# A change to a kernel

A Trainium2 kernel in raw Bass. Each change is traced through the code before it is run; then its result is given, and at the end why.

## The inputs

From the reference program:

~~~python
kernel_name = 'mk_adj_preln_d4_adj_r2_356be4'
~~~

The reference program's inputs, by name, type and shape:

~~~text
x: float32 [2048, 512]
adj: float32 [2048, 2048]
L0_gnn_W_seq: float32 [512, 512]
L0_gnn_a1: float32 [32]
L0_gnn_a2: float32 [32]
L0_gnn_W_out: float32 [512, 512]
L0_gnn_b_out: float32 [512]
L1_gnn_W: float32 [8, 512, 64]
L1_gnn_a1: float32 [8, 64]
L1_gnn_a2: float32 [8, 64]
L1_gnn_W1: float32 [256, 512]
L1_gnn_b1: float32 [256]
L1_gnn_W2: float32 [128, 256]
L1_gnn_b2: float32 [128]
L1_gnn_W3: float32 [256, 128]
L1_gnn_b3: float32 [256]
L1_gnn_W4: float32 [512, 256]
L1_gnn_b4: float32 [512]
L2_gnn_adj_scaling_factor: float32 []
L2_gnn_weight: float32 [512, 512]
L2_gnn_wgt_alpha: float32 []
L2_gnn_act_alpha: float32 []
L2_gnn_act_alpha2: float32 []
~~~

## The kernel

This version passes the check below. Parts that the changes do not touch are left out, as marked.

~~~python
from contextlib import ExitStack, contextmanager
import numpy as np
import concourse.bass as bass
from concourse import mybir
ALU = mybir.AluOpType
ACT = mybir.ActivationFunctionType
AXX = mybir.AxisListType.X
dt = mybir.dt
F32, F16, BF16, U8, I8, I32, FP8 = dt.float32, dt.float16, dt.bfloat16, dt.uint8, dt.int8, dt.int32, dt.float8e4
ds = bass.ds
P = 128
N, D = 2048, 512
NT = N // P
KT = D // P
CH = 4
NC = NT // CH
# ... lines 17 to 60 left out
def prepare(nc, k):
    H = k.heads[0]
    with ExitStack() as ctx:
# ... lines 64 to 68 left out
        av = sb("av0", [P, 2, D], F32)
        prod = [k.V[:, NT - KT * (j + 1):NT - KT * j, :] for j in range(2)]
# ... lines 71 to 78 left out
        x_in = [sem(f"x_in{c}") for c in range(NC)]
        consts, setup, cleared, wl_in, sc_in = (sem(f"s_{n}") for n in ("consts", "setup", "cleared", "wl_in", "sc_in"))
        ab_made, a_turned, a_taken, a8_made = (sem(f"s_{n}") for n in ("ab_made", "adj_turned", "adj_taken", "a8_made"))
        multiplied, folded = sem("s_multiplied"), sem("s_folded")
# ... lines 83 to 88 left out
        def _(sp):
            def tokens(c):
                sp.dma_start(k.X[:, CH * c:CH * c + CH, :], k.x[CW * c:CW * c + CW, :].rearrange("(t p) n -> p t n", p=P)).then_inc(x_in[c], 16)
            tokens(0)
            sp.dma_start(w[:], k.w[0].rearrange("(k p) n -> p k n", p=P)).then_inc(wl_in, 16)
            for j in range(2):
                sp.dma_start(av[:, j, :], k.a[0][j].unsqueeze(0).to_broadcast([P, D])).then_inc(wl_in, 16)
# ... lines 96 to 99 left out
            for i, ap in enumerate((k.s_adj, k.s_wgt, k.s_act, k.s_act2)):
                sp.dma_start(k.scal[:, i:i + 1], ap.unsqueeze(0).to_broadcast([P, 1])).then_inc(sc_in, 16)
            with sp.Fori(1, NC) as c:
                for s in range(CH):
                    sp.wait_ge(ab_made, 4 * c + (s - 3))
                    sp.wait_ge(a8_made, 4 * c + (s - 3))
                    sp.dma_start(stage[s][:], k.adj[ds(512 * c + 128 * s, P), :]).then_inc(adj_in[s], 16)
            sp.wait_ge(sc_in, 64)
        @block.gpsimd
        def _(pool):
# ... lines 110 to 117 left out
            pool.tensor_tensor(prod[1], w[:], av[:, 1, :].unsqueeze(1).to_broadcast([P, KT, D]), ALU.mult).then_inc(multiplied, 1)
# ... lines 119 to 127 left out
        def _(dve):
            def statistics(t):
                dve.wait_ge(x_in[t // CH], 16)
                dve.bn_stats(k.bn6[:, t, :], k.X[:, t, :]).then_inc(stats, 1)
# ... lines 132 to 155 left out
            dve.tensor_tensor(prod[0], w[:], av[:, 0, :].unsqueeze(1).to_broadcast([P, KT, D]), ALU.mult).then_inc(folded, 1)
# ... lines 157 to 159 left out
            fold(dve, k, 0, 0, prod[0]).then_inc(folded, 1)
            for_pe(0)
            dve.wait_ge(multiplied, 1)
            fold(dve, k, 0, 1, prod[1]).then_inc(folded, 1)
# ... lines 164 to 180 left out
            dve.tensor_scalar(k.ecol[:, NT:2 * NT], k.ecol[:, 0:NT], -1.0, 1.0, ALU.mult, ALU.add)
        @block.scalar
        def _(act):
# ... lines 184 to 188 left out
            def normed(t):
# ... lines 190 to 193 left out
                act.activation(h[t % 2][:], k.X[:, t, :], ACT.Relu, bias=k.nmr[:, t:t + 1], scale=k.rstd[:, t:t + 1]).then_inc(h_made, 1)
# ... lines 195 to 255 left out
def chunk_norm(dve, k, c, stats, stats_in, did, sd_made, scale=None):
# ... lines 257 to 259 left out
    for t in range(CH * c, CH * c + CH):
        last = dve.bn_aggr(k.mv[:, t, :], k.bn6[:, t, :])
    last.then_inc(stats_in, 1)
    dve.wait_ge(stats_in, c + 1)
    did(dve.tensor_scalar(k.rv[:, cs], k.mv[:, cs, 1], EPS, None, ALU.add))
# ... lines 265 to 270 left out
def fold(dve, k, i, j, prod):
    H = k.heads[i]
    for f in range(KT):
        last = dve.tensor_reduce(k.wab[:, i, f, 32 * j:32 * j + H], prod[:, f, :].rearrange("p (h d) -> p h d", h=H), AXX, ALU.add)
    return last
def ln_finish(k, act, dve, s_var, s_sd, did=None):
# ... lines 277 to 280 left out
    dve.tensor_scalar(k.rv[:], k.mv[:, :, 1], EPS, None, ALU.add).then_inc(s_var, 1)
# ... lines 282 to 285 left out
def newton(dve, did, r, v, tmp):
    did(dve.tensor_tensor(tmp, r, r, ALU.mult))
    did(dve.tensor_tensor(tmp, tmp, v, ALU.mult))
    did(dve.tensor_scalar(tmp, tmp, -0.5, 1.5, ALU.mult, ALU.add))
    did(dve.tensor_tensor(r, r, tmp, ALU.mult))
LN_STEPS = 6
def project(nc, k, i):
    H = k.heads[i]
    with ExitStack() as ctx:
        sb, pb, sem = scope(nc, ctx)
        w = k.w1
# ... lines 297 to 318 left out
        def _(sp):
            def both(c, s):
                sp.dma_start(S8[s][:], k.a8_dram[ds(CW * c + P * s, P), :]).then_inc(s8_in[s], 16)
                sp.dma_start(AT[s][:], k.at8_dram[:, ds(CH * c + s, 1), :].rearrange("p t n -> p (t n)")).then_inc(s8_in[s], 16)
            for s in range(CH):
                both(0, s)
            with sp.Fori(0, NC - 1) as c:
                for s in range(CH):
                    sp.wait_ge(s8_diag, 4 * c + (s + 1))
                    sp.dma_start(k.s8_dram[ds(CW * c + P * s, P), :], S8[s][:]).then_inc(s8_out[s], 16)
# ... lines 329 to 338 left out
        def _(act):
            v_taken.fill(act)
            def norm_to(t, b):
# ... lines 342 to 344 left out
                act.activation(h[b][:], k.X[:, ds(t, 1), :].rearrange("p t n -> p (t n)"), ACT.Relu,
                               bias=k.nmr[:, ds(t, 1)], scale=k.rstd[:, ds(t, 1)]).then_inc(h_ready, 1)
            def values(t, b):
                act.wait_ge(v_ready, t + 1)
                act.activation(k.V[:, ds(t, 1), :].rearrange("p t n -> p (t n)"), psV[b][:], ACT.Copy).then_inc(v_taken.sem, 1)
            def degrees(t, s):
# ... lines 351 to 357 left out
                act.activation(k.deg[:, ds(t, 1)], dsum[:], ACT.Copy).then_inc(deg_moved, 1)
# ... lines 359 to 372 left out
        def _(dve):
# ... lines 374 to 377 left out
            def symmetric(c, s):
                t = 4 * c + s
                a = S8[s][:].bitcast(FP8)
                b = S8[s][:, ds(t * P, P)].bitcast(FP8)
                dve.wait_ge(s8_in[s], 32 * c + 32)
                dve.tensor_tensor(a, a, AT[s][:].bitcast(FP8), ALU.add, saturate=False).then_inc(s8_sum, 1)
                dve.wait_ge(s8_sum, t + 1)
                dve.tensor_tensor(b, b, I4[:], ALU.add, saturate=False).then_inc(s8_diag, 1)
            def chunk(c, b):
# ... lines 387 to 397 left out
                dve.tensor_reduce(hs[:, ds(c, 1), :].rearrange("p c k -> p (c k)"), hT[b][:], AXX, ALU.add).then_inc(s_ms, 1)
                dve.wait_ge(r_ready, c + 1)
                dve.tensor_copy(k.arow[0:H, ds(CW * c, CW)], psR[b][0:H, :])
                dve.tensor_copy(k.brow[0:H, ds(CW * c, CW)], psR[b][32:32 + H, :]).then_inc(r_taken.sem, 1)
# ... lines 402 to 404 left out
            dve.tensor_tensor(hs[:, 0:2, :], hs[:, 0:2, :], hs[:, 2:4, :], ALU.add).then_inc(s_ms, 1)
            dve.wait_ge(s_ms, NC + 1)
            dve.tensor_tensor(hs[:, 0, :], hs[:, 0, :], hs[:, 1, :], ALU.add).then_inc(s_ms, 1)
# ... lines 408 to 444 left out
def factors(nc, k, i):
    H = k.heads[i]
    POOL_TILES = 5
    with ExitStack() as ctx:
# ... lines 449 to 455 left out
        if i == 0:
# ... lines 457 to 460 left out
            AT, E = k.AT8[:].bitcast(I32), empty[:].bitcast(I32).unsqueeze(1)
# ... lines 462 to 467 left out
        def _(dve):
# ... lines 469 to 482 left out
            did(dve.tensor_tensor(tb[:], psB[:], mxb[:].to_broadcast([P, NT, H]), ALU.subtract))
            did(dve.tensor_tensor(t0[:], psA[:], mxb[:].to_broadcast([P, NT, H]), ALU.add))
# ... lines 485 to 490 left out
            if i == 0:
# ... lines 492 to 497 left out
                dve.tensor_tensor(AT[:, 0:n], AT[:, 0:n], E.to_broadcast([P, n, N // 4]), ALU.bitwise_or)
        @block.gpsimd
        def _(pool):
            if i == 0:
# ... lines 502 to 504 left out
                pool.tensor_tensor(AT[:, NT - n:NT], AT[:, NT - n:NT], E.to_broadcast([P, n, N // 4]), ALU.add)
# ... lines 506 to 529 left out
def attend(nc, k, i):
# ... lines 531 to 540 left out
    with ExitStack() as ctx:
# ... lines 542 to 574 left out
        def _(sp):
            def load(n, j, head):
# ... lines 577 to 579 left out
                sp.dma_start(abc[u][:], k.a_dram[ds(head, 1), u * HW:(u + 1) * HW].to_broadcast([P, HW])).then_inc(a_in[u], 16)
# ... lines 581 to 586 left out
        def _(act):
# ... lines 588 to 598 left out
            def step(n, j, h, head):
                u = j % U
                for g in range(G):
                    if running(n):
# ... lines 603 to 607 left out
                        for jt in range(g * GT + on_dve[g], (g + 1) * GT):
                            last = act.activation(neg[u][:, jt, :].bitcast(I8), abc[u][:], ACT.Sign,
                                                  bias=k.bc[:, 0, jt, ds(head, 1)])
# ... lines 611 to 621 left out
        def _(dve):
# ... lines 623 to 629 left out
            def step(n, j, h, head):
# ... lines 631 to 645 left out
                if running(n):
                    for g in range(G + 2):
                        if g == 0:
                            dve.wait_ge(a_in[u], 16 * head + 16)
                        if g < G:
                            if started(n, U):
                                group_free(dve, n, g)
                            for jt in range(g * GT, g * GT + on_dve[g]):
                                last = dve.tensor_scalar(neg[u][:, jt, :], abc[u][:], k.bc[:, 1, jt, ds(head, 1)], EDGE,
# ... lines 655 to 666 left out
                if running(n, 2) and not k.merge_on_pool[i]:
                    out_ps.over(dve, G * (n - 2) + G - 1)
                    r = raw[u][:].rearrange("p t s l w -> p (t s) l w")
                    dve.scalar_tensor_tensor(r[:, :, 0, :], r[:, :, 1, :], 1.0 / LO, r[:, :, 0, :], ALU.mult,
                                             ALU.add).then_inc(merged, 1)
# ... lines 672 to 679 left out
        def _(pool):
            def scale(h):
                if started(h, 1):
                    pool.wait_ge(v_lo, h)
                for s in range(2):
                    col = k.cc[:, s, :, ds(h, 1)]
                    pool.tensor_tensor(vf[:, :, s, 0:DH], k.V[:, :, ds(h * DH, DH)], col.to_broadcast([P, NT, DH]), ALU.mult)
# ... lines 687 to 691 left out
            def step(n, j, h, head):
                u = j % U
                v = 1 - u
                if running(n, 3):
                    prev = head - 1 - v
                    r = raw[v]
                    if k.merge_on_pool[i]:
# ... lines 699 to 703 left out
                        pool.tensor_tensor(q[:, :, 0, :], q[:, :, 0, :], q[:, :, 1, :], ALU.add).then_inc(merged, 1)
                    pool.wait_ge(merged, n - 2)
                    for s in range(2):
                        last = pool.tensor_tensor(r[:, :, s, 0, :], r[:, :, s, 0, :],
                                                  k.rc[:, s, v * IT:(v + 1) * IT, ds(prev, 1)].to_broadcast([P, IT, W]), ALU.mult)
                    last.then_inc(scaled, 1)
                    pool.wait_ge(scaled, n - 2)
                    pool.tensor_tensor(tot[:], r[:, :, 0, 0, :], r[:, :, 1, 0, :], ALU.add).then_inc(summed, 1)
                if u == 1 and running(n) and h:
                    rest(head + 1, 1 - j // 2)
                for g in k.on_pool[i]:
                    if running(n):
# ... lines 716 to 718 left out
                        pool.tensor_tensor(pos[u][:].bitcast(I32)[:, q:q + GT],
                                           k.AT8[:].bitcast(I32)[:, sl, u * HW // 4:(u + 1) * HW // 4],
                                           neg[u][:].bitcast(I32)[:, sl], ALU.add).then_inc(pos_pool, 1)
                if running(n, 3):
                    pool.wait_ge(inverted, n - 2)
                    pool.tensor_tensor(k.V[:, v * IT:(v + 1) * IT, ds((head - 1 - v) * DH, DH)], tot[:, :, 0:DH],
                                       inv[:].to_broadcast([P, IT, DH]), ALU.mult).then_inc(stored, 1)
# ... lines 726 to 743 left out
                            g = c // GT
                            if t == 0 and c % GT == 0:
                                pe.wait_ge(cut, G * n + g + 1)
                                for done, groups in ((pos_dve, k.comp_dve[i]), (pos_pool, k.on_pool[i])):
                                    if g in groups:
                                        pe.wait_ge(done, len(groups) * n + groups.index(g) + 1)
                                passed(pe, pe_passed)
                            whole = g not in cg
                            if whole:
                                m = k.AT8[:, c, u * HW + t * P:u * HW + (t + 1) * P]
                            else:
                                m = pos[u][:, cg.index(g) * GT + c % GT, t * P:(t + 1) * P]
                            pe.matmul(ps[:, t, 0:2 * W], m.bitcast(FP8), pair[b][:, c, 0].rearrange("p l w -> p (l w)"),
                                      start=(c == 0), stop=(c == NT - 1), skip_group_check=True)
                            width = 2 if whole else 1
                            last = pe.matmul(ps[:, t, 2 * W * (2 - width):4 * W], neg[u][:, c, t * P:(t + 1) * P].bitcast(FP8),
                                             pair[b][:, c, S - width:S].rearrange("p s l w -> p (s l w)"),
                                             start=False, stop=(c == NT - 1), skip_group_check=True)
                            if t == IT - 1 and c % GT == GT - 1 and g < G - 1:
                                last.then_inc(group_used, 1)
                        if t % 2:
                            last.then_inc(rows_done, 1)
def run(eng, step, H):
    for n in range(4):
        step(n, n, True, n // 2)
    with every(eng, 2, H - 2, 2) as h0:
        for j in range(4):
            step(2 * h0 + j, j, True, h0 + j // 2)
    for n in range(2 * H - 4, 2 * H + 3):
        step(n, n % 4, n // 2 + 1 < H, n // 2)
def finish0(nc, k):
    with ExitStack() as ctx:
        sb, pb, sem = scope(nc, ctx)
        w = sb("wout", [P, KT, D], F32)
        bias = sb("bout", [P, D], F32)
        o = [sb(f"o0_{s}", [P, D], F32) for s in range(2)]
        oT = [sb(f"o0T_{s}", [P, KT, P], F32) for s in range(2)]
        z = [sb(f"z0_{s}", [P, D], F32) for s in range(2)]
        e = [sb(f"e0_{s}", [P, D], F32) for s in range(2)]
        psT = [pb(f"o_psT{s}", [P, KT, P]) for s in range(2)]
        psO = [pb(f"o_psO{s}", [P, D]) for s in range(2)]
        w_in, x_out = sem("o_w_in"), sem("o_x_out")
        x_in = [sem(f"o_x_in{c}") for c in range(NC)]
        o_copied, t_done, p_done, z_made, m_made, x_made, st_made = (
            sem(f"o_{n}") for n in ("copied", "turned", "product", "z", "m", "x", "stats"))
        r_made = sem("o_r")
        av = sb("av1", [P, 2, D], F32)
        prod = [sb(f"prod1_{j}", [P, KT, D], F32) for j in range(2)]
        w1_in, multiplied, stats_in, ln, sd_made = (sem(f"o_{n}") for n in ("w1_in", "multiplied", "stats_in", "ln", "sd"))
        wt = sb("wt", [P, KT, D], F32)
        sq = sb("wt_squares", [P, KT * D], BF16)
        st = sb("wstat", [P, 8], F32)
        psW = pb("w_ps", [P, 2])
        w2_in, wsum, wsq, wtot, wsteps, wroot = (sem(n) for n in ("w2_in", "w_sums", "w_squares", "w_totals", "w_steps", "w_root"))
        wflat = wt[:].rearrange("p k n -> p (k n)")
        oT_taken, e_taken = Ring(sem("o_T_taken"), 2), Ring(sem("o_e_taken"), 2)
        block = ctx.enter_context(nc.Block())
        @block.sync
        def _(sp):
            sp.dma_start(w[:], k.w_out.rearrange("(k p) n -> p k n", p=P)).then_inc(w_in, 16)
            sp.dma_start(bias[:], k.b_out.unsqueeze(0).to_broadcast([P, D])).then_inc(w_in, 16)
            for c in range(NC):
                sp.dma_start(k.X[:, CH * c:CH * c + CH, :], k.x[CW * c:CW * c + CW, :].rearrange("(t p) n -> p t n", p=P)).then_inc(x_in[c], 16)
            sp.dma_start(k.w1[:], k.w[1].rearrange("(k p) n -> p k n", p=P)).then_inc(w1_in, 16)
            for j in range(2):
                sp.dma_start(av[:, j, :], k.a[1][j].unsqueeze(0).to_broadcast([P, D])).then_inc(w1_in, 16)
            sp.dma_start(wt[:], k.w2.rearrange("(k p) n -> p k n", p=P)).then_inc(w2_in, 16)
            with sp.Fori(0, NC) as c:
                sp.wait_ge(x_made, 4 * c + 4)
                sp.dma_start(k.x1_dram[ds(CW * c, CW), :].rearrange("(t p) n -> p t n", p=P),
                             k.X[:, ds(4 * c, 4), :]).then_inc(x_out, 16)
            sp.wait_ge(x_out, 16 * NC)
        @block.gpsimd
        def _(pool):
            def tile(c, s, first):
                t = 4 * c + s
                if not (first and s < 2):
                    pool.wait_ge(t_done, t - 1)
                pool.tensor_copy(o[s % 2][:], k.V[:, ds(t, 1), :].rearrange("p t n -> p (t n)")).then_inc(o_copied, 1)
            for s in range(CH):
# ... lines 824 to 832 stand in the diff
        def _(pe):
            pe.wait_ge(w_in, 32)
            def turn(c, s):
                t = 4 * c + s
                pe.wait_ge(o_copied, t + 1)
                oT_taken.free(pe, t)
                for f in range(KT):
                    last = pe.transpose(psT[s % 2][:, f, :], o[s % 2][:, f * P:(f + 1) * P], k.ident[:])
                last.then_inc(t_done, 1)
            def product(c, s):
                t = 4 * c + s
                oT_taken.over(pe, t)
                z_free(pe, c, s)
                for f in range(KT):
                    last = pe.matmul(psO[s % 2][:], oT[s % 2][:, f, :], w[:, f, :], start=(f == 0), stop=(f == KT - 1))
                last.then_inc(p_done, 1)
            def z_free(pe, c, s):
                if 4 * c + s >= 2:
                    pe.wait_ge(z_made, 4 * c + (s - 1))
            def chunk(c):
                turn(c, 0)
                for s in range(CH):
                    if s + 1 < CH:
                        turn(c, s + 1)
                    product(c, s)
            for c in range(NC):
                chunk(c)
                if c in (0, 1):
                    pe.wait_ge(wsum if c == 0 else wsq, 1)
                    pe.matmul(psW[:, c:c + 1], k.ones[:], st[:, 2 * c:2 * c + 1], start=True, stop=True).then_inc(wtot, 1)
        @block.scalar
        def _(act):
            oT_taken.fill(act)
            e_taken.fill(act)
            def expo(t):
                s = t % CH
                act.wait_ge(m_made, t + 1)
                act.activation(e[s % 2][:], e[s % 2][:], ACT.Exp).then_inc(e_taken.sem, 1)
            def chunk(c, first):
                for s in range(CH):
                    t = 4 * c + s
                    act.wait_ge(t_done, t + 1)
                    if not (first and s < 2):
                        act.wait_ge(p_done, t - 1)
                    act.activation(oT[s % 2][:], psT[s % 2][:], ACT.Copy).then_inc(oT_taken.sem, 1)
                    if t >= 2:
                        expo(t - 2)
                    if c and s == 3:
                        root(c - 1)
                    if (c, s) == (1, 3):
                        act.wait_ge(wsteps, 2)
                        act.activation(sq[:], wflat, ACT.Square, accum_out=st[:, 2:3]).then_inc(wsq, 1)
                    if (c, s) == (2, 2):
                        act.wait_ge(wsteps, 3)
                        act.activation(st[:, 4:5], st[:, 3:4], ACT.Sqrt).then_inc(wroot, 1)
            def root(c):
                cs = slice(CH * c, CH * c + CH)
                act.wait_ge(ln, CHUNK_LN * c + 1)
                act.activation(k.sd[:, cs], k.rv[:, cs], ACT.Sqrt).then_inc(sd_made, 1)
            for c in range(NC):
                chunk(c, c == 0)
            for t in range(NT - 2, NT):
                expo(t)
            root(NC - 1)
# ... lines 897 to 920 stand in the diff
            def weight_centred():
                dve.wait_ge(wtot, 1)
                quantise(dve.tensor_scalar(st[:, 1:2], psW[:, 0:1], 1.0 / (D * D), None, ALU.mult))
                quantise(dve.tensor_scalar(wflat, wflat, st[:, 1:2], None, ALU.subtract))
            def weight_variance():
                dve.wait_ge(wtot, 2)
                quantise(dve.tensor_scalar(st[:, 3:4], psW[:, 1:2], 1.0 / (D * D - 1), None, ALU.mult))
            def weight_scaled():
                dve.wait_ge(wroot, 1)
                quantise(dve.reciprocal(st[:, 5:6], st[:, 4:5]))
                quantise(dve.reciprocal(st[:, 6:7], k.scal[:, 1:2]))
                quantise(dve.tensor_scalar(wflat, wflat, st[:, 5:6], st[:, 6:7], ALU.mult, ALU.mult))
                quantise(dve.tensor_scalar(wflat, wflat, 1.0, -1.0, ALU.min, ALU.max))
            def weight_rounded():
                quantise(dve.tensor_scalar(wflat, wflat, 7.0, MAGIC, ALU.mult, ALU.add))
                quantise(dve.tensor_scalar(k.wq[:].rearrange("p k n -> p (k n)"), wflat, -MAGIC, None, ALU.add))
            weight = {(0, 1): weight_sum, (1, 0): weight_centred, (2, 0): weight_variance,
# ... lines 938 to 951 stand in the diff
    for t in range(NT):
        dve.bn_aggr(k.mv[:, t, :], k.bn6[:, t, :])
def finish1(nc, k):
    with ExitStack() as ctx:
        sb, pb, sem = scope(nc, ctx)
        w1 = sb("m_w1", [P, 4, 256], F32)
        w2 = sb("w2", [P, 2, P], F32)
        w3 = sb("w3", [P, 256], F32)
        w4 = sb("w4", [P, 2, D], F32)
        b1, b2, b3 = sb("b1", [P, 2], F32), sb("b2", [P, 1], F32), sb("b3", [P, 2], F32)
        b4 = sb("b4", [P, D], F32)
        st = [sb(f"m_st{s}", [P, D], F32) for s in range(2)]
        e = [sb(f"m_e{s}", [P, D], F32) for s in range(2)]
        en = [sb(f"m_en{s}", [P, D], F32) for s in range(2)]
        eT = [sb(f"m_eT{b}", [P, KT, CW], F32) for b in range(2)]
        o1 = sb("m_o1", [P, 2, CW], F32)
        o2 = sb("m_o2", [P, CW], F32)
        o3 = sb("m_o3", [P, 2, CW], F32)
        z = sb("m_z", [P, D], F32)
        psT = [pb(f"m_psT{s}", [P, KT, P]) for s in range(2)]
        psM = [pb(f"m_psM{s}", [P, CW]) for s in range(2)]
        psO = [pb(f"m_psO{s}", [P, D]) for s in range(CH)]
        w_in, x_in, st_made, x_made = sem("m_w_in"), sem("m_x_in"), sem("m_stats"), sem("m_x")
        steps, e_made, en_made, t_done = sem("m_steps"), sem("m_exp"), sem("m_enc"), sem("m_turned")
        layer, relu, p_done, z_made = sem("m_layer"), sem("m_relu"), sem("m_product"), sem("m_z")
        eT_made, at8_in = sem("m_eT_made"), sem("m_at8_in")
        block = ctx.enter_context(nc.Block())
        RELUS = 5
        STEPS = 3
        @block.sync
        def _(sp):
            for dst, src in ((w1[:], k.m_w1.rearrange("(k p) n -> p k n", p=P)), (w2[:], k.m_w2.rearrange("(k p) n -> p k n", p=P)),
                             (w3[:], k.m_w3), (w4[:], k.m_w4.rearrange("(k p) n -> p k n", p=P)), (b1[:], k.m_b1),
                             (b2[:], k.m_b2), (b3[:], k.m_b3), (b4[:], k.m_b4.unsqueeze(0).to_broadcast([P, D]))):
                sp.dma_start(dst, src).then_inc(w_in, 16)
            sp.dma_start(k.X[:], k.x1_dram[:].rearrange("(t p) n -> p t n", p=P)).then_inc(x_in, 16)
            sp.dma_start(k.AT8[:], k.at8_dram).then_inc(at8_in, 16)
            sp.wait_ge(at8_in, 16)
        @block.vector
        def _(dve):
            def exponent(t):
                did = Chain(dve, steps, STEPS * t)
                a, q = st[t % 2][:], e[t % 2][:]
                if t >= 2:
                    dve.wait_ge(en_made, t - 1)
                did(dve.tensor_scalar(a, k.V[:, t, :], k.ecol[:, NT + t:NT + t + 1], None, ALU.mult))
                did(dve.scalar_tensor_tensor(a, k.meanV[:], k.ecol[:, t:t + 1], a, ALU.mult, ALU.add))
                did(dve.tensor_scalar(q, a, 0.0, None, ALU.min))
            def encode(t):
                dve.wait_ge(e_made, t + 1)
                if t >= 2:
                    dve.wait_ge(t_done, t - 1)
                dve.scalar_tensor_tensor(en[t % 2][:], st[t % 2][:], 0.0, e[t % 2][:], ALU.max, ALU.add).then_inc(en_made, 1)
            def out(t):
                x = k.X[:, t, :]
                dve.wait_ge(p_done, t + 1)
                dve.tensor_tensor(z[:], psO[t % CH][:], b4[:], ALU.add).then_inc(z_made, 1)
                dve.wait_ge(z_made, t + 1)
                dve.tensor_tensor(x, x, z[:], ALU.add).then_inc(x_made, 1)
                dve.wait_ge(x_made, t + 1)
                dve.bn_stats(k.bn6[:, t, :], x).then_inc(st_made, 1)
            for c in range(NC + 2):
                if c == 2:
                    dve.wait_ge(w_in, 128)
                    dve.wait_ge(x_in, 16)
                for s in range(CH + 1):
                    t = CH * c + s
                    if c < NC and s < CH:
                        exponent(t)
                    if c < NC and s:
                        encode(t - 1)
                    if c >= 2 and s:
                        out(t - 1 - 2 * CH)
            aggregate(dve, k, st_made)
        @block.scalar
        def _(act):
            def expo(t):
                act.wait_ge(steps, STEPS * (t + 1))
                act.activation(e[t % 2][:], e[t % 2][:], ACT.Exp).then_inc(e_made, 1)
            def turned(t):
                s = t % CH
                act.wait_ge(t_done, t + 1)
                act.activation(eT[t // CH % 2][:, :, s * P:(s + 1) * P], psT[s % 2][:], ACT.Copy, bias=-1.0).then_inc(eT_made, 1)
            def relus(c, rs):
                for r in rs:
                    dst, bias = ((o1[:, 0, :], b1[:, 0:1]), (o1[:, 1, :], b1[:, 1:2]), (o2[:], b2[:]),
                                 (o3[:, 0, :], b3[:, 0:1]), (o3[:, 1, :], b3[:, 1:2]))[r]
                    act.wait_ge(layer, RELUS * c + r + 1)
                    act.activation(dst, psM[(r + 1) % 2][:] if r > 1 else psM[r][:], ACT.Relu, bias=bias).then_inc(relu, 1)
# ... lines 1041 to 1058 left out
        def _(pe):
# ... lines 1060 to 1071 left out
            for c in range(NC):
# ... lines 1073 to 1075 left out
                for r in range(2):
                    for f in range(4):
                        last = pe.matmul(psM[r][:], w1[:, f, r * P:(r + 1) * P], eT[c % 2][:, f, :], start=(f == 0), stop=(f == 3))
# ... lines 1079 to 1090 left out
                for s in range(CH):
                    t = CH * c + s
                    if c:
                        pe.wait_ge(z_made, t - 3)
                    for f in range(2):
                        last = pe.matmul(psO[s][:], o3[:, f, s * P:(s + 1) * P], w4[:, f, :], start=(f == 0), stop=(f == 1))
                    last.then_inc(p_done, 1)
                turn(CH * c + CH + 3)
def support(nc, k):
    AHEAD = 2
    with ExitStack() as ctx:
# ... lines 1102 to 1123 left out
        def _(dve):
# ... lines 1125 to 1135 left out
            def integer(t, s):
# ... lines 1137 to 1139 left out
                dve.tensor_scalar(xq[s][:], h[s][:], -MAGIC, None, ALU.add).then_inc(x_ready, 1)
            def quantise(t, s):
# ... lines 1142 to 1145 left out
                did(dve.tensor_scalar(a, a, 15.0, MAGIC, ALU.mult, ALU.add))
                dve.tensor_scalar(k.Q[:, ds(t, 1), :].rearrange("p t n -> p (t n)"), a, -MAGIC, None, ALU.add).then_inc(q_made, 1)
# ... lines 1148 to 1161 left out
        def _(pool):
            def chunk(c):
                for s in range(CH):
# ... lines 1165 to 1167 left out
                    pool.tensor_scalar(h[s][:], h[s][:], 15.0, MAGIC, ALU.mult, ALU.add).then_inc(h_rounded, 1)
            chunks(pool, chunk)
        @block.scalar
        def _(act):
            ln_finish(k, act, None, s_var, s_sd)
            act.wait_ge(s_ln, LN_STEPS)
            def norm(t, s):
# ... lines 1175 to 1177 left out
                act.activation(h[s][:], k.X[:, ds(t, 1), :].rearrange("p t n -> p (t n)"), ACT.Relu,
                               bias=k.nmr[:, ds(t, 1)], scale=k.rstd[:, ds(t, 1)]).then_inc(h_ready, 1)
# ... lines 1180 to 1226 left out
def propagate(nc, k):
    with ExitStack() as ctx:
# ... lines 1229 to 1238 left out
        names = ("deg_steps", "col", "prod", "stats", "ln", "sd", "z", "zhi", "zlo", "taken")
        deg_steps, c_made, p_done, stats, ln, sd_made, z_made, z_hi, z_lo, taken = (sem(f"l_{n}") for n in names)
# ... lines 1241 to 1244 left out
        def _(sp):
            for q in range(4):
                sp.dma_start(S8[:, 4 * q:4 * q + 4, :], k.s8_dram[q * CW:(q + 1) * CW, :].rearrange("(t p) n -> p t n", p=P)).then_inc(a_in[q], 16)
            with sp.Fori(0, NT) as t:
                sp.wait_ge(taken, 2 * NT + t + 1)
                sp.dma_start(k.out[ds(P * t, P), :], k.X[:, ds(t, 1), :].rearrange("p t n -> p (t n)")).then_inc(s_out, 16)
            sp.wait_ge(s_out, 16 * NT)
        def flat(x, t):
            return x[:, ds(t, 1)].rearrange("p t n -> p (t n)")
        @block.gpsimd
        def _(pool):
            def columns(r, t, s, src, first):
                if not (first and s < 2):
                    pool.wait_ge(p_done, NT * r + t - 1)
                pool.tensor_copy(col[s % 2][:].bitcast(I32), src[:].bitcast(I32)[:, :, ds(t * 32, 32)]).then_inc(c_made, 1)
# ... lines 1260 to 1297 left out
        def _(act):
            act.wait_ge(deg_steps, 2)
            act.activation(dt_[:], dinv[:], ACT.Sqrt).then_inc(root, 1)
            for c in range(NC):
# ... lines 1302 to 1305 left out
                for s in range(CH):
# ... lines 1307 to 1309 left out
                    act.activation(zf[s][:], k.X[:, t, :], ACT.Relu, bias=k.nmr[:, t:t + 1], scale=k.rstd[:, t:t + 1]).then_inc(z_made, 1)
                    act.activation(Z[:, t, 0, :], k.X[:, t, :], ACT.Relu, bias=k.nmr[:, t:t + 1], scale=k.rstd[:, t:t + 1]).then_inc(z_hi, 1)
            with every(act, 0, NT, 2) as t:
                for s in range(2):
                    act.wait_ge(taken, NT + t + (s + 1))
                    act.activation(Y[:, ds(t + s, 1), 0, :].rearrange("p t n -> p (t n)"), zf[s][:], ACT.Copy).then_inc(z_hi, 1)
        @block.vector
        def _(dve):
# ... lines 1318 to 1330 left out
            def residual(t):
                dve.wait_ge(p_done, t + 1)
                dve.scalar_tensor_tensor(k.X[:, t, :], ps[:, t % 8, :], k.scal[:, 7:8], k.X[:, t, :], ALU.mult, ALU.add).then_inc(taken, 1)
                dve.wait_ge(taken, t + 1)
                dve.bn_stats(k.bn6[:, t, :], k.X[:, t, :]).then_inc(stats, 1)
            def norm(c):
                chunk_norm(dve, k, c, stats, stats_in, Chain(dve, ln, LNS * c), sd_made, dm[:, CH * c:CH * c + CH])
            def low(c):
                for t in range(CH * c, CH * c + CH):
                    dve.wait_ge(z_made, t + 1)
# ... lines 1341 to 1349 left out
            with every(dve, 0, NT, 2) as t:
                for s in range(2):
                    dve.wait_ge(p_done, NT + t + (s + 1))
                    dve.tensor_scalar(zf[s][:], ps[:, 4 * s, :], fac[:, ds(t + s, 1)], None, ALU.mult).then_inc(taken, 1)
                    dve.wait_ge(z_hi, NT + t + (s + 1))
                    dve.tensor_tensor(Y[:, ds(t + s, 1), 1, :].rearrange("p t n -> p (t n)"), zf[s][:],
                                      Y[:, ds(t + s, 1), 0, :].rearrange("p t n -> p (t n)"), ALU.subtract).then_inc(z_lo, 1)
            with every(dve, 0, NT, 2) as t:
                for s in range(2):
                    x = flat(k.X, t + s)
                    dve.wait_ge(p_done, 2 * NT + t + (s + 1))
                    dve.scalar_tensor_tensor(x, ps[:, 4 * s, :], 0.5 / YS, x, ALU.mult, ALU.add).then_inc(taken, 1)
# ... lines 1362 to 1365 left out
def program(nc, args, out):
# ... lines 1367 to 1387 left out
    with ExitStack() as ctx:
# ... lines 1389 to 1398 left out
        k.bn6 = sb("bn6", [P, NT, 6], F32)
# ... lines 1400 to 1406 left out
        for i in range(2):
            with ExitStack() as rows:
                sr = scope(nc, rows)[0]
                k.X = sr(f"X_{i}", [P, NT, D], F32)
# ... lines 1411 to 1413 left out
                else:
                    with ExitStack() as weight:
                        k.w1 = scope(nc, weight)[0]("w1", [P, KT, D], F32)
# ... lines 1417 to 1421 left out
        k.X = sb("X_2", [P, NT, D], F32)
# ... lines 1423 to 1451 left out
~~~

## The check

Each version is built for the chip and then run in the instruction-level simulator with its race detector on. The run must end, and the outputs must be finite and agree with the reference within bounds. A version can fail by a data race, a semaphore race, a deadlock, NaN or inf, wrong values, a read of memory that it has not written, or a refusal by the build. The simulator fills memory that was never written with NaN and refuses most reads of bytes that still belong to an earlier tile.

## Change 1, to the kernel above

~~~diff
--- before.py
+++ after.py
@@ -824,9 +824,10 @@
                 tile(0, s, True)
             pool.wait_ge(w1_in, 48)
             for j in range(2):
-                pool.tensor_tensor(prod[j][:], k.w1[:], av[:, j, :].unsqueeze(1).to_broadcast([P, KT, D]), ALU.mult).then_inc(multiplied, 1)
                 for s in range(CH):
                     tile(j + 1, s, False)
+                    last = pool.tensor_tensor(prod[j][:, s, :], k.w1[:, s, :], av[:, j, :], ALU.mult)
+                last.then_inc(multiplied, 1)
             for s in range(CH):
                 tile(3, s, False)
         @block.tensor
@@ -897,24 +898,27 @@
         @block.vector
         def _(dve):
             dve.wait_ge(w_in, 32)
-            def tile(c, s, first):
-                t = 4 * c + s
-                x = k.X[:, ds(t, 1), :].rearrange("p t n -> p (t n)")
+            def exponent(t):
+                b = t % 2
                 dve.wait_ge(p_done, t + 1)
-                dve.tensor_tensor(z[s % 2][:], psO[s % 2][:], bias[:], ALU.add).then_inc(z_made, 1)
+                if t >= 2:
+                    dve.wait_ge(x_made, t - 1)
+                dve.tensor_tensor(z[b][:], psO[b][:], bias[:], ALU.add).then_inc(z_made, 1)
                 dve.wait_ge(z_made, t + 1)
-                dve.tensor_scalar(e[s % 2][:], z[s % 2][:], 0.0, None, ALU.min).then_inc(m_made, 1)
+                dve.tensor_scalar(e[b][:], z[b][:], 0.0, None, ALU.min).then_inc(m_made, 1)
+            def tile(t):
+                b = t % 2
                 e_taken.over(dve, t)
-                dve.scalar_tensor_tensor(z[s % 2][:], z[s % 2][:], 0.0, e[s % 2][:], ALU.max, ALU.add).then_inc(r_made, 1)
+                dve.scalar_tensor_tensor(z[b][:], z[b][:], 0.0, e[b][:], ALU.max, ALU.add).then_inc(r_made, 1)
                 dve.wait_ge(r_made, t + 1)
-                if s == 0:
-                    dve.wait_ge(x_in[c], 16)
-                dve.scalar_tensor_tensor(x, z[s % 2][:], -1.0, x, ALU.add, ALU.add).then_inc(x_made, 1)
+                dve.wait_ge(x_in[t // CH], 16)
+                dve.scalar_tensor_tensor(k.X[:, t, :], z[b][:], -1.0, k.X[:, t, :], ALU.add, ALU.add).then_inc(x_made, 1)
                 dve.wait_ge(x_made, t + 1)
-                dve.bn_stats(k.bn6[:, ds(t, 1), :].rearrange("p t n -> p (t n)"), x).then_inc(st_made, 1)
+                dve.bn_stats(k.bn6[:, t, :], k.X[:, t, :]).then_inc(st_made, 1)
             def norm(c):
                 chunk_norm(dve, k, c, st_made, stats_in, Chain(dve, ln, CHUNK_LN * c), sd_made)
             quantise = Chain(dve, wsteps)
+            exponent(0)
             def weight_sum():
                 dve.wait_ge(w2_in, 16)
                 dve.tensor_reduce(st[:, 0:1], wflat, AXX, ALU.add).then_inc(wsum, 1)
@@ -938,14 +942,16 @@
                       (2, 3): weight_scaled, (3, 0): weight_rounded}
             for c in range(NC):
                 for s in range(CH):
-                    tile(c, s, c == 0)
-                    if c and s == 1:
+                    if CH * c + s + 1 < NT:
+                        exponent(CH * c + s + 1)
+                    tile(CH * c + s)
+                    if c and s == 0:
                         norm(c - 1)
                     if (c, s) in weight:
                         weight[c, s]()
-                if c < 2:
-                    dve.wait_ge(multiplied, c + 1)
-                    fold(dve, k, 1, c, prod[c])
+                if c >= 2:
+                    dve.wait_ge(multiplied, c - 1)
+                    fold(dve, k, 1, c - 2, prod[c - 2])
             norm(NC - 1)
 def aggregate(dve, k, st_made):
     dve.wait_ge(st_made, NT)
~~~

### Trace

1. The hunks in order.
- Hunk 1, GpSimd in `finish0`: each whole product `prod[j]` becomes four slices `prod[j][:, s, :]`, one after each `tile(j + 1, s, False)`; `multiplied` rides on the fourth slice.
- Hunk 2, VectorE: `tile` is split into `exponent(t)` (psO, z, e, `p_done`, `x_made`, `z_made`, `m_made`) and `tile(t)` (`e_taken`, `r_made`, `x_in`, `x_made`, `st_made`); `exponent(0)` comes before the loop.
- Hunk 3, VectorE loop: `exponent(t+1)` precedes `tile(t)`; `norm(c - 1)` moves from s == 1 to s == 0; the folds move from c = 0, 1 to c = 2, 3.

2. Hunk 1 operands. KT = 512/128 = 4 = CH, so s = 0..3 covers every slice of `prod[j]`, shape [128, 4, 512]. The three operands are [128, 512] fp32 in SBUF, legal on GpSimd. `k.w1` and `av` arrive by three DMAs on `w1_in`, and `pool.wait_ge(w1_in, 48)` stands before the loop. No buffer is added.

3. Does the one increment cover four slices? The Trainium skill, GPSIMD Engine Reference, says each core takes its own 16 partitions of every instruction and moves on once its share is done, and that an instruction completes when all eight cores have read and written. Each core therefore handles slices 0 to 2 before slice 3. The slices are disjoint from each other and from `o`. `multiplied` reaches 1 after tile 7 and 2 after tile 11; the folds wait for c - 1 = 1 at c = 2 and 2 at c = 3, reading `prod[0]` and `prod[1]`. The counts agree.

4. A wait the new loop must be tested against. ScalarE runs `expo(t - 2)` after the copy of `oT` for tile t. The old VectorE tile(t) needs `e_taken.over(dve, t)`, that is expo(t) if `over` meant count t+1. Then expo(t) follows ScalarE step t+2, whose `act.wait_ge(p_done, t - 1)` gives p_done >= t+1, product(t), and `t_done >= t+3`, turn(t+2). TensorE order in a chunk: turn0, turn1, product0, turn2, product1, turn3, product2, product3, then the next chunk's turn4, turn5, product4. `Ring` and `Chain` are left out; `fill`, `free` and `over` are read from their use: `over(eng, t)` stands before the reader of item t.

5. First trips of the new order. VectorE: exponent(0), exponent(1), tile(0), exponent(2), tile(1), exponent(3), tile(2), exponent(4), tile(3).
- exponent(0): product0 needs ScalarE step 0 only.
- exponent(1): product1 needs step 1; `z_free` is idle for t < 2.
- tile(0): expo(0) follows step 2, which needs turn2 and p_done >= 1, both issued before product1. It runs.
- exponent(2): p_done >= 3, product2 needs step 2 and z_made >= 1. Step 2's copy precedes expo(0). `x_made >= 1` comes from tile(0).
- tile(1): expo(1) follows step 3, needing turn3 and p_done >= 2; m_made >= 2 is from exponent(1).
- exponent(3): product3 needs step 3 and z_made >= 2.
- tile(2): expo(2) follows step 4, needing turn4. TensorE first passes product3, then `pe.wait_ge(wsum, 1)` after chunk 0. `weight_sum` is at (0, 1), directly after tile(1), so it is ahead of tile(2).

6. Middle trips, general rule. Step t+1's copy, needed by exponent(t+1) through product(t+1), comes after expo(t-1) on ScalarE, which needs m_made >= t from exponent(t-1), already issued. tile(t) needs step t+2, hence turn(t+2), which lies behind product(t+1) at worst; that product needs z_made >= t, also past. The extra ScalarE waits are the places a cycle could form.

7. `root(c - 1)` at ScalarE (c, 3), t = 4c+3, after expo(4c+1). It waits on `ln >= CHUNK_LN * (c-1) + 1`, the first chained step of norm(c-1). New VectorE order at c = 1: exponent(5), tile(4), norm(0). tile(4) needs expo(4), in step 6, before root(0). norm(0) takes `sd_made` as an argument; the lines using it are left out, and root is its only producer. Question: does ScalarE reach root(0) while VectorE sits in norm(0)? Step 7: `t_done >= 8` needs turn7, which follows product5 (z_made >= 4, met); `p_done >= 6` is product5, done for exponent(5). Then expo(5) needs m_made >= 6, given by exponent(5), issued before tile(4). So root(0) is reached with `ln` >= 1 from norm(0), and norm(0) can finish. The same holds at c = 2 (exponent(9), expo(9) in step 11) and c = 3 (exponent(13), expo(13) in step 15). turn7's `oT_taken.free` needs step 5 at most, and `o_copied >= 8` needs t_done >= 6.

8. The statistics read by norm(c-1) are those of tiles 4c-4..4c-1; `chunk_norm` receives `st_made`, and its wait is left out. If it waits for 4c, st_made has been 4c since tile(4c-1), and tile(4c) lies between the last `bn_stats` and `bn_aggr`.

9. Weight chain. (1, 0): after norm(0), `weight_centred` waits wtot >= 1, the matmul after chunk 0, done. ScalarE (1, 3), after root(0), waits wsteps >= 2; `weight_centred` needs only norm(0) to end, which needs root(0), issued earlier. The Square gives wsq; TensorE waits for it after chunk 1. VectorE meanwhile: exponent(6), tile(5) with expo(5) done, exponent(7), tile(6) needing expo(6) in step 8 and turn8, behind the wsq matmul, whose Square no longer depends on VectorE. (2, 0): VectorE runs exponent(9), tile(8), norm(1), `weight_variance`. ScalarE (2, 2) is step 10: copy, expo(8), then `act.wait_ge(wsteps, 3)`.

10. That last pair needs tracing. wsteps counts `quantise` calls: two in `weight_centred`, the third in `weight_variance`; `weight_sum` increments `wsum` instead. So wsteps >= 3 needs `weight_variance`, which the loop places after `norm(c - 1)` at (2, 0), since `if c and s == 0: norm(c - 1)` precedes `weight[c, s]()`. norm(1) needs the square root `k.sd` of chunk 1, signalled by `sd_made` from root(1), issued at ScalarE (2, 3), step 11, after the wsteps wait of step 10. The cycle: ScalarE waits wsteps >= 3; `weight_variance` sits behind norm(1); norm(1) needs root(1); root(1) sits behind the ScalarE wait. This corrects step 7 for c = 2: root(1) is not reached. In the old order `weight_variance` at (2, 0) came before norm(1) at (2, 1), which broke the cycle. The wait on `sd_made` stands in omitted lines 265 to 270; the printed signature, the closing `root(NC - 1)` paired with `norm(NC - 1)`, and root's wait on `ln` show the handshake.

11. Hazards before that point. z[b] is rewritten in exponent(t) after `dve.wait_ge(x_made, t - 1)`, which covers its last reader in tile(t-2). e[b] was last read by the `r_made` instruction of tile(t-2), waited on there, after expo(t-2). psO[b] reuse keeps `z_free`. exponent(t+1) uses the other parity from tile(t). `x_in[t // CH]` guards each X tile, and `exponent(0)` follows `dve.wait_ge(w_in, 32)` for `bias`.

12. Weighing. The new memory accesses of tiles 0 to 9 are ordered by printed waits; the single `multiplied` increment is the softest, and its reader, the fold after c = 2, lies beyond the stall. The cycle of step 10 holds on every schedule, at tile 8 on VectorE and step 10 on ScalarE. The forecast is a deadlock.

Verdict before the run: it deadlocks (chance of passing: 5 in 100).

### Result

The version deadlocked.

~~~text
DeadlockException: Deadlock detected!
simulate(): machine quiescent with 14 timeline(s) still parked — deadlock:
  Core 0: DVE waits for ACT, ACT waits for DVE.
  The program has branches, so an instruction said to be still to come may never run.
  Core 0: DVE is stuck at I-4417 (Reciprocal, kernel.py:266): o_sd (Sem185) is 1 and must be >= 2. ACT I-4237 (Activation, kernel.py:892) would add 1, but comes 6 instructions after I-4230, where ACT is stuck; 2 more instructions would add to it.
  Core 0: ACT is stuck at I-4230 (Activation, kernel.py:888): w_steps (Sem19
~~~

## Trying a fix

Step 10 found it: VectorE, in `norm(1)`, needs `o_sd` 2 but has 1; ScalarE stands at the `Sqrt` that waits for `wsteps` 3 (`w_steps`, where the message is cut), ahead of `root(1)`. The repair must issue `weight_variance` before `norm(1)`; swapping the two `if` statements keeps `norm` at s == 0.

~~~diff
--- before.py
+++ after.py
@@ -946,8 +946,8 @@
                         exponent(CH * c + s + 1)
                     tile(CH * c + s)
+                    if (c, s) in weight:
+                        weight[c, s]()
                     if c and s == 0:
                         norm(c - 1)
-                    if (c, s) in weight:
-                        weight[c, s]()
                 if c >= 2:
                     dve.wait_ge(multiplied, c - 1)
~~~

At (2, 0) `weight_variance` needs `wtot` 2, which TensorE issued before product 9, so `exponent(9)` already implies it. `wsteps` then reaches 3, ScalarE passes to `root(1)`, and `norm(1)` ends. At (1, 0) and (3, 0) the swap restores the old weight-before-norm order without a new wait. The remaining risk is a fault after tile 8 that the stall hid, such as the late folds or the single `multiplied` increment; their printed counts agree, so a pass is likely. Chance of passing: 88 in 100.

The patched version passed the check.

The run confirms that weight-before-norm order ends the stall and that the folds and the single `multiplied` increment pass; it was not run on a chip, and no hunk was tested alone. The patch cures the fault. `norm(c - 1)` now follows the weight step, also at (1, 0) and (3, 0), where no cycle stood. "must issue `weight_variance` before `norm(1)`" is too strong: breaking the cycle's order on ScalarE would also do.

## Why change 1 failed

The rule is that no wait may depend on an increment that lies behind it through in-order queues. The Trainium skill, PSUM — Partial Sum Buffer, states that the ScalarE and VectorE queues are strict FIFO. Before the change norm(1) ran at (2, 1), after `weight_variance` at (2, 0), and that order protected both waits. A chip would hang too, since these waits cannot be met in any timing (not run).

The trace in hindsight. Step 10 decided it; it counts the printed `quantise` calls, and that each of them adds one to `wsteps` is read from the use of `Chain`, which is left out. Step 7 was false at c = 2, "The same holds at c = 2", as step 10 corrected. Step 6 was false in saying that the copy of ScalarE step t+1 "comes after expo(t-1)": that copy follows expo(t-2) and precedes expo(t-1), which does not change the forecast. The message settles the doubt of steps 7 and 10, which rested on left-out lines: `chunk_norm` does wait on `o_sd`, at a Reciprocal. Steps 4 and 8 also rested on left-out lines (`Ring`, `Chain`, the `st_made` wait). The patched version keeps the single `multiplied` increment of step 3, and the race detector accepted it there.

To carry over. When a reordering puts a wait on another engine ahead of instructions that it used to follow, list every wait the partner engine passes before its answering increment, and check that none of those needs, directly or through further engines, an increment that now stands behind the moved wait.
